# A change to a kernel

A Trainium2 kernel in raw Bass. Each change is traced through the code before it is run; then its result is given, and at the end why.

## The inputs

From the reference program:

~~~python
kernel_name = 'mk_adj_ffn_d2_adj_r2_b71f40'
~~~

The reference program's inputs, by name, type and shape:

~~~text
x: float32 [32, 256, 128]
adj: float32 [32, 256, 256]
L0_gnn_w_se: float32 [3, 128]
L0_gnn_b_se: float32 [3]
L0_gnn_conv1_w: float32 [128, 128, 1]
L0_gnn_bn1_g: float32 [128]
L0_gnn_bn1_b: float32 [128]
L0_gnn_bn1_m: float32 [128]
L0_gnn_bn1_v: float32 [128]
L0_gnn_conv2_w: float32 [128, 128, 17]
L0_gnn_bn2_g: float32 [128]
L0_gnn_bn2_b: float32 [128]
L0_gnn_bn2_m: float32 [128]
L0_gnn_bn2_v: float32 [128]
L0_gnn_w_msg: float32 [128, 128]
L0_gnn_b_msg: float32 [128]
L0_gnn_w_ih: float32 [384, 256]
L0_gnn_b_ih: float32 [384]
L0_gnn_w_hh: float32 [384, 128]
L0_gnn_b_hh: float32 [384]
L0_ffn_W_in: float32 [128, 644]
L0_ffn_conv_w: float32 [384, 4]
L0_ffn_conv_b: float32 [384]
L0_ffn_dt_bias: float32 [4]
L0_ffn_A_log: float32 [4]
L0_ffn_D: float32 [4]
L0_ffn_norm_w: float32 [256]
L0_ffn_W_out: float32 [256, 128]
L0_ffn_W_lin: float32 [128, 128]
L0_ffn_b_lin: float32 [128]
L1_gnn_weight: float32 [128, 128]
L1_gnn_bias: float32 [128]
L1_ffn_router_w: float32 [8, 128]
L1_ffn_w1: float32 [8, 341, 128]
L1_ffn_w2: float32 [8, 128, 341]
L1_ffn_w3: float32 [8, 341, 128]
~~~

## The kernel

This version passes the check below. Parts that the changes do not touch are left out, as marked.

~~~python
from contextlib import ExitStack
import concourse.bass as bass
from concourse import mybir
F32 = mybir.dt.float32
F32R = mybir.dt.float32r
ACT = mybir.ActivationFunctionType
ALU = mybir.AluOpType
AX = mybir.AxisListType
P = 128
BS = 32
N = 256
T = 4
G = 2
S = T * P
STEPS = BS * N // S
NT = STEPS * T
EPS = 1e-5
# ... lines 18 to 20 left out
    def back(self, lag):
        q = self.p - lag
        return Step(self.u + q // self.mod, q % self.mod, self.steps, self.mod)
    def live(self):
        return not isinstance(self.t, int) or 0 <= self.t < self.steps
def run_steps(eng, body, lags, steps=STEPS, mod=2):
    head = lags // mod + 1
    for t in range(mod * head):
        body(Step(t // mod, t % mod, steps, mod))
    with eng.Fori(head, steps // mod) as u:
        for p in range(mod):
            body(Step(u, p, steps, mod))
    for t in range(steps, steps + lags):
        body(Step(t // mod, t % mod, steps, mod))
def need(eng, sem, count):
    if isinstance(count, int) and count <= 0:
        return
    eng.wait_ge(sem, count)
def hold(eng, sem, count):
    need(eng, sem, count)
    if not isinstance(count, int):
        eng.nop(nofuse=True)
class Pair:
    def __init__(self, hi, lo):
        self.hi, self.lo = hi, lo
# ... lines 46 to 48 left out
    pe.matmul(out, lhsT.hi, rhs.hi, start=start, stop=False)
    pe.matmul(out, lhsT.hi, rhs.lo, start=False, stop=False)
    return pe.matmul(out, lhsT.lo, rhs.hi, start=False, stop=stop)
class Phase:
# ... lines 53 to 58 left out
    def sb(self, name, shape, dt=F32):
        return self.ctx.enter_context(self.nc.sbuf_tensor(self.name + name, shape, dt))
    def pair(self, name, shape):
        return Pair(self.sb(name + "_hi", shape, F32R), self.sb(name + "_lo", shape, F32R))
    def psum(self, name, shape):
        return self.ctx.enter_context(self.nc.psum_tensor(self.name + name, shape, F32))
    def sem(self, name):
        self.sems.append(self.nc.alloc_semaphore(name=self.name + name))
        return self.sems[-1]
def column(v):
    return v.rearrange("(p a) -> p a", a=1)
def spread(v, parts=P):
    return bass.AP(v.tensor, v.offset, [[0, parts]] + list(v.ap))
# ... lines 72 to 87 left out
def gnn_phase(nc, x_dram, adjT_dram, adj_dram, w, X, deg, eye):
    TAPS = 17
# ... lines 90 to 92 left out
    MS = M + EVEN - 1
# ... lines 94 to 97 left out
    with ExitStack() as ctx:
        ph = Phase(nc, ctx, "g_")
        sb, pair, sem = ph.sb, ph.pair, ph.sem
# ... lines 101 to 110 left out
        vecs = sb("vecs", [P, 14])
# ... lines 112 to 115 left out
        minus_half = sb("minus_half", [P, 4])
# ... lines 117 to 125 left out
        xs = pair("xs", [P, 2, S])
# ... lines 127 to 129 left out
        hs = pair("hs", [P, G, MS])
# ... lines 131 to 167 left out
        p_z = ph.psum("p_z", [P, S])
# ... lines 169 to 171 left out
        consts = sem("consts")
# ... lines 173 to 189 left out
        ghn_done, gh_ready, r_done, z_done, n_done = (sem(s) for s in ("ghn_done", "gh_ready", "r_done", "z_done", "n_done"))
        tr_ready, tz_ready, rg_ready, u_ready, tn_ready, d_ready, g_ready, hT_ready = (
            sem(s) for s in ("tr_ready", "tz_ready", "rg_ready", "u_ready", "tn_ready", "d_ready", "g_ready", "hT_ready"))
        back_done, x_updated = sem("back_done"), sem("x_updated")
        weights = [(w_lr, w["w_lr"]), (conv1, w["conv1T"]), (w_msg, w["w_msgT"]), (conv2, w["conv2T"]), (w_hh, w["w_hhT"]), (w_ih, w["w_ihT"])]
        FIRST, CONV2 = 3, 3
        stages = [sb(f"stage{k}", [P, dst.hi.shape[1]]) for k, (dst, _) in enumerate(weights)]
        w_in = [sem(f"w_in{k}") for k in range(len(weights))]
# ... lines 198 to 202 left out
            def body(s):
                if s.live():
                    hold(sp, mv_done, T * (s.t - 1))
                    sp.dma_start(X[:, bass.ts(s.t, T), :], x_dram[bass.ts(s.t, T)].rearrange("t p d -> p t d")).then_inc(x_in[s.p], 16)
                    hold(sp, masked, s.t - 1)
                    sp.dma_start(adjT[:, s.p], adjT_dram[bass.ts(s.t, G)].rearrange("g (a m) n -> m g a n", m=P)).then_inc(adj_in[s.p], 16)
                    hold(sp, deg_done, T * (s.t - 1))
                    sp.dma_start(adj[:, s.p], adj_dram[bass.ts(s.t, G)].rearrange("g (a n) m -> n (g a) m", n=P)).then_inc(rows_in[s.p], 16)
                if isinstance(s.t, int) and s.t == 0:
                    sp.dma_start(b_msg[:], spread(w["b_msg"])).then_inc(loaded, 16)
# ... lines 213 to 243 left out
            def body(s):
                a, b = s.back(1), s.back(2)
                if s.live():
                    layer_norm_rstd(pool, s, mv, veps, minus_half, rstd, mv_done, veps_done, rstd_done, xn_ready)
                if a.live():
                    need(pool, t1_ready, a.t + 1)
                    hold(pool, left_ready, a.t)
                    pool.tensor_scalar(t2[:], t1[:], lr_cols[:, 1:2], lr_cols[:, 2:3], ALU.mult, ALU.add).then_inc(t2_ready, 1)
                    pool.wait_ge(t2_ready, a.t + 1)
                    pool.tensor_tensor(q[:], t1[:], t2[:], ALU.mult).then_inc(q_ready, 1)
                    pool.wait_ge(h1_hi_f, 2 * (a.t + 1))
                    pool.tensor_tensor(hsf[:], h1f[:, 1, :, 0:MS], h1f[:, 0, :, 1:1 + MS], ALU.add).then_inc(hs_ready, 1)
                    pool.wait_ge(hs_hi, a.t + 1)
                    need(pool, conv2_done, 2 * a.t)
                    pool.tensor_tensor(hs.lo[:], hsf[:], hs.hi[:].bitcast(F32), ALU.subtract).then_inc(hs_split, 1)
                if b.live():
                    pool.wait_ge(tn_ready, b.t + 1)
                    need(pool, g_ready, b.t)
                    pool.tensor_tensor(xd[:], xf[:, b.p], tn[:], ALU.subtract).then_inc(d_ready, 1)
# ... lines 263 to 430 left out
        def _(pe):
            pe.wait_ge(w_split_first, FIRST)
            pe.wait_ge(bn_ready, 11)
            def body(s):
# ... lines 435 to 506 left out
            run_steps(pe, body, 2)
HEADS = 4
HD = 64
DI = HEADS * HD
# ... lines 511 to 524 stand in the diff
def dt_phase(nc, w, X, XT, table, deg, dinv, next_weights, cum_dram, eye):
    PAIR = 2 * T
    PAIRS = NT // PAIR
    COLS = NT * HEADS
    with ExitStack() as ctx:
        ph = Phase(nc, ctx, "t_")
        sb, sem = ph.sb, ph.sem
        w_dt = sb("w_dt", [P, HEADS])
        b_lin = sb("b_lin", [P, P])
        dt_bias, A_log, A_neg = (sb(s, [P, HEADS]) for s in ("dt_bias", "A_log", "A_neg"))
        upper, ones = sb("upper", [P, P]), sb("ones", [P, P])
        minus_half = sb("minus_half", [P, PAIR])
        eps = sb("eps", [P, 1])
# ... lines 538 to 542 left out
        cum, total = sb("cum", flat), sb("total", flat)
# ... lines 544 to 547 left out
        p_cum, p_total = ph.psum("p_cum", flat), ph.psum("p_total", flat)
# ... lines 549 to 553 left out
        def live(k):
            return 0 <= k < PAIRS
        @block.sync
        def _(sp):
# ... lines 558 to 564 left out
            rows = cum_dram.rearrange("h (c t p) -> c t h p", c=2, p=P)
# ... lines 566 to 571 left out
        def _(pool):
# ... lines 573 to 577 left out
            for k in range(PAIRS + 1):
# ... lines 579 to 585 left out
                if live(b):
# ... lines 587 to 589 left out
                    xt = X[:, b * PAIR:(b + 1) * PAIR, :]
                    pool.tensor_tensor(xt, xt, bb, ALU.add).then_inc(q["biased"], 1)
        @block.scalar
        def _(act):
            act.preload_act_table_set("natural_log_exp_and_others")
            act.wait_ge(q["consts"], 3)
            act.activation(logs[:], deg[:], ACT.Ln, bias=eps[:, 0:1]).then_inc(q["logs_done"], 1)
            act.wait_ge(q["logs_done"], 1)
            act.activation(rough[:], logs[:], ACT.Exp, scale=-0.5).then_inc(q["rough_done"], 1)
            act.wait_ge(q["loaded"], 16 * 5)
            act.activation(A_neg[:], A_log[:], ACT.Exp).then_inc(q["A_ready"], 1)
            for k in range(PAIRS):
                for h in range(2):
                    act.wait_ge(q["xT_done"], 2 * k + h + 1)
                    act.activation(XT[:, (2 * k + h) * S:(2 * k + h + 1) * S], p_xT[k % 2][:, h], ACT.Copy).then_inc(q["XT_ready"], 1)
            act.wait_ge(q["u_ready"], 1)
            act.activation(absu[:], u[:], ACT.Abs).then_inc(q["e_ready"], 1)
            act.wait_ge(q["e_ready"], 1)
            act.activation(e[:], absu[:], ACT.Exp, scale=-1.0).then_inc(q["e_ready"], 1)
# ... lines 609 to 615 stand in the diff
            act.activation(turned[:], p_turned[:], ACT.Copy).then_inc(q["turned_ready"], 1)
        @block.vector
        def _(dve):
            for k in range(PAIRS + 1):
                a = k - 1
                if live(k):
                    need(dve, q["rstd_done"], k - 1)
                    for j in range(PAIR):
                        dve.bn_stats(stats[:, k % 2, j, :], X[:, k * PAIR + j, :]).then_inc(q["stats_done"], 1)
# ... lines 625 to 627 left out
                if live(a):
                    need(dve, q["xT_done"], 2 * (a - 1))
                    dve.wait_ge(q["rstd_done"], a + 1)
                    for j in range(PAIR):
                        dve.tensor_scalar(xn[:, a % 2, j, :], X[:, a * PAIR + j, :], mv[:, a % 2, j, 0:1], rstd[:, a % 2, j:j + 1],
                                          ALU.subtract, ALU.mult).then_inc(q["xn_ready"], 1)
                if k == 2:
                    dve.wait_ge(q["rough_done"], 1)
                    dve.wait_ge(q["consts"], 3)
                    dve.scalar_tensor_tensor(out=vr[:], in0=deg[:], scalar=EPS, in1=rough[:], op0=ALU.add, op1=ALU.mult).then_inc(q["chain"], 1)
# ... lines 638 to 646 left out
            dve.tensor_tensor(u[:], p_dt[:], per_head(dt_bias[:]), ALU.add).then_inc(q["u_ready"], 1)
            dve.wait_ge(q["e_ready"], 3)
            dve.wait_ge(q["u_ready"], 1)
            dve.scalar_tensor_tensor(out=dt[:], in0=u[:], scalar=0.0, in1=l[:], op0=ALU.max, op1=ALU.add).then_inc(q["dt_ready"], 1)
            dve.wait_ge(q["dt_ready"], 1)
# ... lines 652 to 662 stand in the diff
                b = s - 1
                if s < STEPS:
                    k, h = divmod(s, 2)
                    pe.wait_ge(q["xn_ready"], T * (s + 1))
# ... lines 667 to 670 left out
                if b >= 0:
                    if b == 0:
                        pe.wait_ge(q["loaded"], 16 * 5)
                        pe.wait_ge(q["consts"], 3)
                    pe.wait_ge(q["XT_ready"], b + 1)
                    for j in range(T):
                        t = b * T + j
                        last = pe.matmul(p_dt[:, t], XT[:, t * P:(t + 1) * P], w_dt[:], start=True, stop=True)
                    last.then_inc(q["dt_done"], 1)
# ... lines 680 to 974 stand in the diff
TOPK = 2
H = 341
HP = H + 1
CH = [(0, P), (P, P), (2 * P, H - 2 * P)]
PASS = NT + EX
SLOTS = TOPK * PASS
REGION = PASS * P
# ... lines 982 to 985 left out
RES, XN, ROW = 0, P + 4, 2 * P + 4
# ... lines 987 to 989 left out
        return Pair(*(ctx.enter_context(nc.sbuf_tensor(f"{name}_{part}", shape, F32R)) for part in ("hi", "lo")))
    w2 = ctx.enter_context(nc.sbuf_tensor("w2", [P, len(CH), EX, P], F32))
    return pair("w1", [P, EX, HP]), pair("w3", [P, EX, HP]), w2
def dispatch_phase(nc, w, X, dinv, rows, source, words, pad_at, nothing, experts, adjT_dram, sorted_dram, eye):
    ADJ = 5
    XS, AGG, OUT = 1, 2, 3
# ... lines 996 to 999 left out
    PICK, DEST = TAKE, TAKE + 1
    SETS = STEPS + OUT
    KE = TOPK * EX
    END = STEPS + DEST + 1
    w1, w3, w2 = experts
    with ExitStack() as ctx:
        ph = Phase(nc, ctx, "c_")
        sb, sem = ph.sb, ph.sem
        weight, bias = sb("weight", [P, P]), sb("bias", [P, P])
        router, rev = sb("router", [P, EX]), sb("rev", [P, EX])
        before, ones = sb("before", [P, P]), sb("ones", [P, P])
# ... lines 1011 to 1020 left out
        scale, shift = sb("scale", [P, 2, 2, T]), sb("shift", [P, 2, 2, T])
        eps = sb("eps", [P, 1])
        xs = sb("xs", [P, 2, T, P])
# ... lines 1024 to 1050 left out
        weights = [(w["w1T"], w1), (w["w3T"], w3)]
        raw = [wk.lo[:, :, 0:H].bitcast(F32) for _, wk in weights]
        W_STEP = (4, 6)
        def live(s):
            return 0 <= s < STEPS
# ... lines 1056 to 1343 left out
        ph = Phase(nc, ctx, "e_")
        sb, pair, sem = ph.sb, ph.pair, ph.sem
        w1, w3, w2 = experts
        xg = sb("xg", [P, XG, ROW])
        xT = pair("xT", [P, D3, P])
# ... lines 1349 to 1358 left out
        def live(t):
            return 0 <= t < TICKS and t % (PASS + DRAIN) < PASS
# ... lines 1361 to 1475 left out
def build(nc, ins, out_dram, scratch):
    with ExitStack() as ctx:
        X = ctx.enter_context(nc.sbuf_tensor("x_tokens", [P, NT, P], F32))
        eye = ctx.enter_context(nc.sbuf_tensor("eye", [P, P], F32))
        deg, dinv = (ctx.enter_context(nc.sbuf_tensor(name, [P, NT], F32)) for name in ("deg", "dinv"))
        eye_in = ctx.enter_context(nc.semaphore("eye_in"))
        x_dram = ins["x"].rearrange("b (t p) d -> (b t) p d", p=P)
        with nc.Block() as block:
            @block.sync
            def _(sp):
                sp.dma_start(eye[:], ins["eye"]).then_inc(eye_in, 16)
                sp.wait_ge(eye_in, 16)
# ... lines 1488 to 1494 stand in the diff
        pad_at = ctx.enter_context(nc.sbuf_tensor("pad_at", [P, TOPK * EX], I32))
        nothing = ctx.enter_context(nc.sbuf_tensor("nothing", [P, ROW], F32))
        source = ctx.enter_context(nc.sbuf_tensor("source", [P, TOPK, PASS], I32))
        words = ctx.enter_context(nc.sbuf_tensor("words", [P, TOPK, PASS // QUAD], I32))
        rows = ctx.enter_context(nc.sbuf_tensor("rows", [P, NT, ROW], F32))
# ... lines 1500 to 1503 left out
def kernel(x, adj, L0_gnn_w_se, L0_gnn_b_se, L0_gnn_conv1_w, L0_gnn_bn1_g, L0_gnn_bn1_b, L0_gnn_bn1_m, L0_gnn_bn1_v,
# ... lines 1505 to 1511 left out
    def lay(a, *order):
        a = np.asarray(a)
        return np.ascontiguousarray(a.transpose(*order) if order else a)
    lr_const, w_lr = np.zeros((64, 4), np.float32), np.zeros((P, 64), np.float32)
    w_seT, b_se = np.asarray(L0_gnn_w_se).T, np.asarray(L0_gnn_b_se)
    for copy, (left_low, right_low) in enumerate(((0.0, 0.0), (0.0, -1.0), (-1.0, 0.0))):
        for base, low, forms in ((0, left_low, (("s", 0.0, 2.0), ("s", -1.0, 0.0), ("one", 0.0, -1.0))),
                                 (32, right_low, (("s", 0.0, 1.0), ("one", 0.0, 1.0), ("s", 1.0, 0.0)))):
            for form, (of, slope, offset) in enumerate(forms):
                rows = slice(base + 9 * copy + 3 * form, base + 9 * copy + 3 * form + 3)
                lr_const[rows] = np.stack([b_se if of == "s" else np.ones(3), *(np.full(3, v) for v in (slope, offset, low))], axis=1)
                w_lr[:, rows] = w_seT if of == "s" else 0.0
    arrays = {
# ... lines 1525 to 1534 left out
        "w1T": lay(L1_ffn_w1, 2, 0, 1).reshape(P, -1), "w3T": lay(L1_ffn_w3, 2, 0, 1).reshape(P, -1),
        "w2T": lay(L1_ffn_w2, 2, 0, 1).reshape(H, -1), "routerT": lay(L1_ffn_router_w, 1, 0),
        "rev8": np.arange(EX, 0, -1, dtype=np.float32), "before": np.triu(np.ones((P, P), np.float32), 1),
        "slot_no": np.arange(PASS, dtype=np.float32),
        "bases": np.tile(np.arange(EX, dtype=np.float32) * REGION, TOPK),
# ... lines 1540 to 1546 stand in the diff
        "mask": np.concatenate([np.triu(np.ones((P, P), np.float32)), np.ones((P, P), np.float32), np.triu(np.ones((P, P), np.float32))], axis=1),
    }
    nc = bacc.Bacc("TRN2", target_bir_lowering=False, num_devices=1)
    ins = {name: nc.dram_tensor(f"in_{name}", a.shape, F32, kind="ExternalInput").ap() for name, a in arrays.items()}
    out = nc.dram_tensor("out", (BS, N, P), F32, kind="ExternalOutput").ap()
    scratch = {"cum": nc.dram_tensor("cum_scratch", (HEADS, BS * N), F32, kind="Internal").ap(),
               "sorted0": nc.dram_tensor("sorted0_scratch", (ROWS, ROW), F32, kind="Internal").ap(),
               "sorted1": nc.dram_tensor("sorted1_scratch", (ROWS, ROW), F32, kind="Internal").ap()}
# ... lines 1555 to 1557 left out
~~~

## The check

Each version is built for the chip and then run in the instruction-level simulator with its race detector on. The run must end, and the outputs must be finite and agree with the reference within bounds. A version can fail by a data race, a semaphore race, a deadlock, NaN or inf, wrong values, a read of memory that it has not written, or a refusal by the build. The simulator fills memory that was never written with NaN and refuses most reads of bytes that still belong to an earlier tile.

## Change 1, to the kernel above

~~~diff
--- before.py
+++ after.py
@@ -511,14 +511,14 @@
 DS = 64
 XBC = DI + 2 * DS
 TAPS = 4
-HALF_DT, CUM, OFF = 0, 1, 2
+DT, NEG_CUM = 0, 1
 def mamba_weights(nc, ctx, w):
     shapes = {
         "w_in": ([P, DI + XBC], w["W_in_zx"]),
         "w_outT": ([P, DI], w["W_outT"]),
         "w_lin": ([P, P], w["W_lin"]),
         "vecs": ([P, 3 * TAPS + 3 + 2], w["mamba_vecs"]),
-        "half_D": ([P, HEADS], spread(w["D"])),
+        "D": ([P, 2], w["D"]),
         "mask": ([P, 3 * P], w["mask"]),
     }
     return {name: (ctx.enter_context(nc.sbuf_tensor("m_" + name, shape, F32)), src) for name, (shape, src) in shapes.items()}
@@ -609,7 +609,7 @@
             act.wait_ge(q["e_ready"], 2)
             act.activation(l[:], e[:], ACT.Ln, bias=1.0).then_inc(q["e_ready"], 1)
             act.wait_ge(q["dt_ready"], 1)
-            act.activation(table[:, :, HALF_DT], dt[:], ACT.Copy, scale=0.5).then_inc(q["table_ready"], 1)
+            act.activation(table[:, :, DT], dt[:], ACT.Copy).then_inc(q["table_ready"], 1)
             act.wait_ge(q["cum_done"], 2)
             act.activation(total[:], p_total[:], ACT.Copy).then_inc(q["total_ready"], 1)
             act.wait_ge(q["turned_done"], 1)
@@ -652,11 +652,11 @@
             dve.wait_ge(q["A_ready"], 2)
             dve.tensor_tensor(dA[:], dt[:], per_head(A_neg[:]), ALU.mult).then_inc(q["dA_ready"], 1)
             dve.wait_ge(q["cum_done"], 1)
-            dve.tensor_copy(cum[:], p_cum[:]).then_inc(q["cum_ready"], 1)
-            dve.tensor_copy(table[:, :, CUM], p_cum[:]).then_inc(q["table_ready"], 1)
+            dve.tensor_copy(cum[:, 0:NT:2], p_cum[:, 0:NT:2]).then_inc(q["cum_ready"], 1)
             dve.wait_ge(q["total_ready"], 1)
-            dve.wait_ge(q["cum_ready"], 1)
-            dve.tensor_tensor(table[:, :, OFF], total[:], cum[:], ALU.subtract).then_inc(q["table_ready"], 1)
+            dve.tensor_tensor(cum[:, 1:NT:2], p_cum[:, 1:NT:2], total[:, 0:NT:2], ALU.add).then_inc(q["cum_ready"], 1)
+            dve.wait_ge(q["cum_ready"], 2)
+            dve.tensor_scalar(table[:, :, NEG_CUM], cum[:], -1.0, None, ALU.mult).then_inc(q["table_ready"], 1)
         @block.tensor
         def _(pe):
             for s in range(STEPS + 1):
@@ -680,295 +680,223 @@
             pe.wait_ge(q["dA_ready"], 1)
             pe.matmul(p_cum[:], upper[:], dA[:], start=True, stop=True).then_inc(q["cum_done"], 1)
             pe.matmul(p_total[:], ones[:], dA[:], start=True, stop=True).then_inc(q["cum_done"], 1)
-            pe.wait_ge(q["cum_ready"], 1)
+            pe.wait_ge(q["cum_ready"], 2)
             for c in range(2):
                 half = cum[:, c * (NT // 2):(c + 1) * (NT // 2)].rearrange("p t h -> p (t h)")
                 last = pe.transpose(p_turned[:, c], half, eye[:])
             last.then_inc(q["turned_done"], 1)
 def mamba_phase(nc, weights, X, XT, table, cum_dram, eye):
-    CHUNKS = (1, 2, 0)
+    SILU, DEC, W_LAG, Y_LAG, GATED, OUT = 1, 1, 2, 2, 3, 4
     NB = 3 * P
+    BIG = 3.0e38
     with ExitStack() as ctx:
         ph = Phase(nc, ctx, "m_")
         sb, sem = ph.sb, ph.sem
-        w_in, w_outT, w_lin, vecs, half_D, mask = (weights[name][0] for name in ("w_in", "w_outT", "w_lin", "vecs", "half_D", "mask"))
+        w_in, w_outT, w_lin, vecs, D, mask = (weights[name][0] for name in ("w_in", "w_outT", "w_lin", "vecs", "D", "mask"))
         w_out = sb("w_out", [P, 2, P])
-        minus_half = sb("minus_half", [P, T])
-        xT = sb("xT", [P, 2, S])
+        minus_half, ones, eps = sb("minus_half", [P, T]), sb("ones", [P, 1]), sb("eps", [P, 1])
         cum = sb("cum", [P, 2, HEADS, S])
-        tab = sb("tab", [P, 2, T, 3, HEADS])
-        xp = sb("xp", [P, 3, G, TAPS - 1 + N])
         c_ = sb("c", [P, 2, 3, G, N])
-        xs = sb("xs", [P, 2, S])
-        BC = sb("BC", [P, 2, S])
-        Ct = sb("Ct", [DS, S])
-        xh = sb("xh", [P, T, DI])
+        xs = sb("xs", [P, 3, 2, S])
+        zs = sb("zs", [P, 4, 2, S])
+        Bt, Ct = sb("Bt", [DS, 2, S]), sb("Ct", [DS, 2, S])
         xdt = sb("xdt", [P, 2, T, DI])
-        xD = sb("xD", [P, 2, T, DI])
-        Gm = sb("Gm", [P, G, NB])
+        Gm = sb("Gm", [P, 2, G, NB])
         dec = sb("dec", [P, G, HEADS, NB])
         W = sb("W", [P, 2, G, HEADS, NB])
-        zz = sb("zz", [P, 2, T, DI])
-        y1 = sb("y1", [P, T, DI])
-        y2 = sb("y2", [P, 2, T, DI])
-        sq = sb("sq", [P, DI])
-        ss, ms, rs = sb("ss", [P, T]), sb("ms", [P, T]), sb("rs", [P, T])
-        half_rs = sb("half_rs", [P, 2, T])
-        yT = sb("yT", [P, 2, S])
-        p_x0 = ph.psum("p_x0", [P, S])
-        p_x12 = ph.psum("p_x12", [P, 2, S])
-        p_z = ph.psum("p_z", [P, T, DI])
-        p_xh = ph.psum("p_xh", [P, T, DI])
+        y1 = sb("y1", [P, 2, S])
+        y2 = sb("y2", [P, 2, 2, S])
+        sq = sb("sq", [P, 2, S])
+        ms, rs = sb("ms", [P, 2, T]), sb("rs", [P, 2, T])
+        p_x = ph.psum("p_x", [P, 3, S])
+        p_zY = ph.psum("p_zY", [P, 2, S])
+        p_hG = ph.psum("p_hG", [P, 2, S])
         p_o = ph.psum("p_o", [P, S])
-        p_yT = p_xh[:].rearrange("p t d -> p (t d)").rearrange("p (c n) -> p c n", c=2)
-        p_Y = p_x12[:].rearrange("p a b -> p (a b)").rearrange("p (t d) -> p t d", t=T)
-        p_G = (p_o[:, 0:NB], p_x0[:, 0:NB])
-        p_x = (p_x0[:], p_x12[:, 0, :], p_x12[:, 1, :])
-        names = ("Ct_ready consts w2_done w2_ready tab_ready x_done x_taken taps tanh_ready silu_ready z_done tz_ready "
-                 "zz_ready xh_done xh_ready xdt_ready xD_ready G_done Gm_ready diag_ready off_ready dec_ready W_ready Y_done "
-                 "y1_ready y2_ready ss_ready ms_ready rs_ready hrs_ready yT_done yT_ready out_done x_updated")
+        p_xh = p_hG[:].rearrange("p a b -> p (a b)").rearrange("p (t d) -> p t d", t=T)
+        p_ss = p_zY[:, 0, 0:T]
+        names = ("consts w2_done w2_ready x_done first_tap taps z_done zs_ready xs_ready B_ready C_ready xh_done xdt_ready G_done Gm_ready "
+                 "dec_ready W_ready Y_done y1_ready y2_ready sq_ready ss_done ms_ready rs_ready out_done x_updated")
         q = {s: sem(s) for s in names.split()}
-        xT_in, cum_in = ([sem(f"{name}_in{p}") for p in range(2)] for name in ("xT", "cum"))
+        cum_in = [sem(f"cum_in{p}") for p in range(2)]
         block = ctx.enter_context(nc.Block())
+        END = STEPS + OUT
+        def live(s):
+            return 0 <= s < STEPS
         @block.sync
         def _(sp):
-            def body(s):
-                if s.live():
-                    hold(sp, q["z_done"], s.t - 1)
-                    hold(sp, q["diag_ready"], 16 * (s.t - 1))
-                    hold(sp, q["off_ready"], 8 * (s.t - 1))
-                    sp.dma_start(xT[:, s.p], XT[:, bass.ts(s.t, S)]).then_inc(xT_in[s.p], 16)
-                    src = cum_dram[:, bass.ts(s.t, S)]
-                    sp.dma_start(cum[:, s.p], src.partition_broadcast(P)).then_inc(cum_in[s.p], 16)
-            run_steps(sp, body, 1)
+            for s in range(STEPS):
+                need(sp, q["dec_ready"], 16 * (s - 1))
+                sp.dma_start(cum[:, s % 2], cum_dram[:, s * S:(s + 1) * S].partition_broadcast(P)).then_inc(cum_in[s % 2], 16)
         @block.gpsimd
         def _(pool):
             pool.memset(minus_half[:], -0.5).then_inc(q["consts"], 1)
-            pool.memset(xp[:], 0.0).then_inc(q["consts"], 1)
-            pool.tensor_scalar(half_D[:], half_D[:], 0.5, None, ALU.mult).then_inc(q["consts"], 1)
+            pool.memset(ones[:], 1.0).then_inc(q["consts"], 1)
+            pool.memset(eps[:], EPS).then_inc(q["consts"], 1)
             pool.wait_ge(q["consts"], 3)
-            def body(s):
-                m, y = s.back(1), s.back(3)
-                if s.live():
-                    hold(pool, q["dec_ready"], s.t - 1)
-                    hold(pool, q["xdt_ready"], s.t - 1)
-                    pool.tensor_copy(tab[:, s.p], table[:, bass.ts(s.t, T)]).then_inc(q["tab_ready"], 1)
-                if y.live():
-                    need(pool, q["zz_ready"], y.t + 1)
-                    need(pool, q["yT_done"], y.t - 1)
-                    need(pool, q["y1_ready"], y.t + 1)
-                    pool.tensor_tensor(y2[:, y.p], y1[:], zz[:, y.p], ALU.mult).then_inc(q["y2_ready"], 1)
-                if m.live():
-                    need(pool, q["Y_done"], m.t - 1)
-                    need(pool, q["tab_ready"], m.t + 1)
-                    need(pool, q["xh_ready"], m.t + 1)
-                    xh4 = xh[:].rearrange("p t (h d) -> p t h d", h=HEADS)
-                    half_dt = tab[:, m.p, :, HALF_DT, :].rearrange("p t (h a) -> p t h a", a=1).broadcast_to([P, T, HEADS, HD])
-                    pool.tensor_tensor(xdt[:, m.p].rearrange("p t (h d) -> p t h d", h=HEADS), xh4, half_dt, ALU.mult).then_inc(q["xdt_ready"], 1)
-                    need(pool, q["y1_ready"], m.t - 1)
-                    for j in range(T):
-                        hD = half_D[:].rearrange("p (h a) -> p h a", a=1).broadcast_to([P, HEADS, HD])
-                        pool.tensor_tensor(xD[:, m.p, j].rearrange("p (h d) -> p h d", h=HEADS), xh4[:, j], hD, ALU.mult).then_inc(q["xD_ready"], 1)
-                    need(pool, q["dec_ready"], m.t + 1)
-                    need(pool, q["Gm_ready"], 2 * (m.t + 1))
-                    g1 = Gm[:, 1].rearrange("p (a n) -> p a n", a=1).broadcast_to([P, HEADS, NB])
-                    pool.tensor_tensor(W[:, m.p, 1], dec[:, 1], g1, ALU.mult).then_inc(q["W_ready"], 1)
-                if y.live():
-                    need(pool, q["rs_ready"], y.t)
-                    hold(pool, q["ss_ready"], T * (y.t + 1))
-                    pool.tensor_scalar(ms[:], ss[:], 1.0 / (4 * DI), EPS, ALU.mult, ALU.add).then_inc(q["ms_ready"], 1)
-                    need(pool, q["hrs_ready"], y.t)
-                    need(pool, q["ms_ready"], y.t + 1)
-                    pool.tensor_tensor(rs[:], ms[:], minus_half[:], ALU.pow).then_inc(q["rs_ready"], 1)
-                    need(pool, q["x_updated"], T * (y.t - 1))
-                    hold(pool, q["rs_ready"], y.t + 1)
-                    pool.tensor_scalar(half_rs[:, y.p], rs[:], 0.5, None, ALU.mult).then_inc(q["hrs_ready"], 1)
-            run_steps(pool, body, 3)
+            for s in range(STEPS):
+                need(pool, q["x_updated"], T * (s - 1))
+                pool.wait_ge(q["ms_ready"], s + 1)
+                pool.tensor_tensor(rs[:, s % 2], ms[:, s % 2], minus_half[:], ALU.pow).then_inc(q["rs_ready"], 1)
         @block.scalar
         def _(act):
-            act.preload_act_table(ACT.Exp)
+            act.preload_act_table(ACT.Silu)
             act.wait_ge(q["consts"], 3)
             act.wait_ge(q["w2_done"], 1)
             for k in range(2):
-                act.activation(w_out[:, k, :], p_z[:, k, 0:P], ACT.Copy, scale=vecs[:, 15 + k:16 + k]).then_inc(q["w2_ready"], 1)
-            def body(s):
-                m, y, o = s.back(1), s.back(3), s.back(4)
-                if o.live():
-                    need(act, q["out_done"], o.t)
-                    need(act, q["yT_done"], o.t + 1)
-                    act.activation(yT[:], p_yT, ACT.Copy).then_inc(q["yT_ready"], 1)
-                if m.live():
-                    need(act, q["G_done"], m.t)
-                    need(act, q["silu_ready"], 2 * m.t + 1)
-                    act.activation(Ct[:], BC[DS:P, m.p, :], ACT.Copy).then_inc(q["Ct_ready"], 1)
-                if s.live():
-                    need(act, q["silu_ready"], 2 * (s.t - 1))
-                    need(act, q["taps"], 9 * s.t)
-                    for i, k in enumerate(CHUNKS):
-                        act.wait_ge(q["x_done"], 3 * s.t + i + 1)
-                        px = p_x[k].rearrange("p (g n) -> p g n", g=G)
-                        act.activation(xp[:, k, :, TAPS - 1:], px, ACT.Copy).then_inc(q["x_taken"], 1)
+                act.activation(w_out[:, k, :], p_zY[:, k, 0:P], ACT.Copy, scale=vecs[:, 15 + k:16 + k]).then_inc(q["w2_ready"], 1)
+            for i in range(END):
+                s, d, y, o = i, i - DEC, i - GATED, i - OUT
+                if live(d):
+                    cc = c_[:, d % 2].rearrange("p k g n -> p k (g n)")
+                    act.wait_ge(q["taps"], 9 * (d + 1))
+                    need(act, q["y1_ready"], 2 * (d - 2))
+                    need(act, q["xh_done"], d - 2)
+                    act.activation(xs[:, d % 3], cc[:, 0:2], ACT.Silu).then_inc(q["xs_ready"], 1)
+                    need(act, q["G_done"], d - 1)
+                    act.activation(Bt[:, d % 2], cc[0:DS, 2], ACT.Silu).then_inc(q["B_ready"], 1)
+                    act.activation(Ct[:, d % 2], cc[DS:P, 2], ACT.Silu).then_inc(q["C_ready"], 1)
+                if live(s):
+                    need(act, q["C_ready"], s - 1)
+                    for k in range(3):
+                        act.wait_ge(q["x_done"], 3 * s + k + 1)
                         last_tap = k * TAPS + TAPS - 1
-                        act.activation(c_[:, s.p, k], px, ACT.Identity, scale=vecs[:, last_tap:last_tap + 1],
-                                       bias=vecs[:, 3 * TAPS + k:3 * TAPS + k + 1]).then_inc(q["x_taken"], 1)
-                if m.live():
-                    act.wait_ge(cum_in[m.p], 16 * (m.u + 1))
-                    need(act, q["W_ready"], 2 * m.t)
-                    act.wait_ge(q["tab_ready"], m.t + 1)
+                        act.activation(c_[:, s % 2, k], p_x[:, k].rearrange("p (g n) -> p g n", g=G), ACT.Identity, scale=vecs[:, last_tap:last_tap + 1],
+                                       bias=vecs[:, 3 * TAPS + k:3 * TAPS + k + 1]).then_inc(q["first_tap"], 1)
+                    act.wait_ge(q["z_done"], s + 1)
+                    need(act, q["y2_ready"], s - 3)
+                    act.activation(zs[:, s % 4], p_zY[:], ACT.Silu).then_inc(q["zs_ready"], 1)
+                if live(o):
+                    act.wait_ge(q["ss_done"], o + 1)
+                    need(act, q["rs_ready"], o - 1)
+                    act.activation(ms[:, o % 2], p_ss, ACT.Identity, scale=1.0 / DI, bias=eps[:, 0:1]).then_inc(q["ms_ready"], 1)
+                if live(d):
+                    act.wait_ge(cum_in[d % 2], 16 * (d // 2 + 1))
+                    need(act, q["W_ready"], 2 * d)
                     for g in range(G):
                         for h in range(HEADS):
-                            act.activation(dec[:, g, h, P:2 * P], cum[:, m.p, h, g * N + P:(g + 1) * N], ACT.Exp,
-                                           bias=tab[:, m.p, 2 * g, OFF, h:h + 1]).then_inc(q["off_ready"], 1)
-                    act.wait_ge(q["diag_ready"], 16 * (m.t + 1))
-                    diag = dec[:].rearrange("p g h (b n) -> p (g h) b n", b=3)[:, :, 0:3:2, :]
-                    act.activation(diag, diag, ACT.Exp).then_inc(q["dec_ready"], 1)
-                    need(act, q["z_done"], m.t + 1)
-                    need(act, q["y2_ready"], m.t - 1)
-                    act.activation(zz[:, m.p], p_z[:], ACT.Tanh, scale=0.5).then_inc(q["tz_ready"], 1)
-                    need(act, q["xdt_ready"], m.t)
-                    need(act, q["xD_ready"], T * m.t)
-                    need(act, q["xh_done"], m.t + 1)
-                    act.activation(xh[:], p_xh[:], ACT.Copy).then_inc(q["xh_ready"], 1)
-                if y.live():
-                    need(act, q["ms_ready"], y.t)
-                    need(act, q["y2_ready"], y.t + 1)
-                    for j in range(T):
-                        need(act, q["ss_ready"], T * y.t + j)
-                        act.activation(sq[:], y2[:, y.p, j], ACT.Square, accum_out=ss[:, j:j + 1]).then_inc(q["ss_ready"], 1)
-                if s.live():
-                    need(act, q["xh_done"], s.t)
-                    need(act, q["G_done"], s.t - 1)
-                    act.wait_ge(q["taps"], 9 * (s.t + 1))
-                    cc = c_[:, s.p].rearrange("p k g n -> p k (g n)")
-                    act.activation(BC[:, s.p], cc[:, 2], ACT.Tanh, scale=0.5).then_inc(q["tanh_ready"], 1)
-                    act.activation(xs[:], cc[:, 0:2], ACT.Tanh, scale=0.5).then_inc(q["tanh_ready"], 1)
-            run_steps(act, body, 4)
+                            for lo, hi, b in ((0, N, 0), (N, NB, 1)):
+                                l0 = g * N + b * P
+                                act.activation(dec[:, g, h, lo:hi], cum[:, d % 2, h, l0:l0 + hi - lo], ACT.Exp,
+                                               bias=table[:, d * T + 2 * g + b, NEG_CUM, h:h + 1]).then_inc(q["dec_ready"], 1)
+                if live(y):
+                    need(act, q["ss_done"], y)
+                    act.wait_ge(q["y2_ready"], y + 1)
+                    act.activation(sq[:], y2[:, y % 2], ACT.Square).then_inc(q["sq_ready"], 1)
         @block.vector
         def _(dve):
-            dve.wait_ge(q["consts"], 3)
-            def body(s):
-                m, v, o = s.back(1), s.back(2), s.back(4)
-                if m.live():
-                    dve.wait_ge(cum_in[m.p], 16 * (m.u + 1))
-                    need(dve, q["W_ready"], 2 * m.t)
-                    dve.wait_ge(q["tab_ready"], m.t + 1)
+            for i in range(END):
+                s, d, v, y, o = i, i - DEC, i - W_LAG, i - GATED, i - OUT
+                if live(y):
+                    dve.wait_ge(q["Y_done"], y + 1)
+                    dve.wait_ge(q["xs_ready"], y + 1)
+                    need(dve, q["y2_ready"], y)
+                    for k in range(2):
+                        dve.scalar_tensor_tensor(out=y1[:, k], in0=xs[:, y % 3, k], scalar=D[:, k:k + 1], in1=p_zY[:, k], op0=ALU.mult, op1=ALU.add).then_inc(q["y1_ready"], 1)
+                if live(v):
+                    dve.wait_ge(q["dec_ready"], 16 * (v + 1))
+                    dve.wait_ge(q["Gm_ready"], 2 * (v + 1))
+                    need(dve, q["Y_done"], v - 1)
                     for g in range(G):
-                        for b in range(2):
-                            for h in range(HEADS):
-                                l0 = g * N + b * P
-                                dve.tensor_scalar(dec[:, g, h, 2 * b * P:(2 * b + 1) * P], cum[:, m.p, h, l0:l0 + P],
-                                                  tab[:, m.p, 2 * g + b, CUM, h:h + 1], 0.0, ALU.subtract, ALU.min).then_inc(q["diag_ready"], 1)
-                if o.live():
-                    need(dve, q["hrs_ready"], o.t + 1)
-                    dve.wait_ge(q["out_done"], o.t + 1)
-                    for j in range(T):
-                        xt = X[:, o.t * T + j, :]
-                        dve.scalar_tensor_tensor(out=xt, in0=p_o[:, j * P:(j + 1) * P], scalar=half_rs[:, o.p, j:j + 1], in1=xt,
+                        gm = Gm[:, v % 2, g].rearrange("p (a n) -> p a n", a=1).broadcast_to([P, HEADS, NB])
+                        dve.scalar_tensor_tensor(out=W[:, v % 2, g], in0=dec[:, g], scalar=BIG, in1=gm, op0=ALU.min, op1=ALU.mult).then_inc(q["W_ready"], 1)
+                if live(y):
+                    dve.wait_ge(q["y1_ready"], 2 * (y + 1))
+                    dve.wait_ge(q["zs_ready"], y + 1)
+                    need(dve, q["out_done"], y - 1)
+                    need(dve, q["sq_ready"], y - 1)
+                    dve.tensor_tensor(y2[:, y % 2], y1[:], zs[:, y % 4], ALU.mult).then_inc(q["y2_ready"], 1)
+                if live(d):
+                    dve.wait_ge(q["xh_done"], d + 1)
+                    need(dve, q["Y_done"], d - 1)
+                    dt = table[:, d * T:(d + 1) * T, DT].rearrange("p t (h a) -> p t h a", a=1).broadcast_to([P, T, HEADS, HD])
+                    dve.tensor_tensor(xdt[:, d % 2].rearrange("p t (h e) -> p t h e", h=HEADS), p_xh.rearrange("p t (h e) -> p t h e", h=HEADS), dt, ALU.mult).then_inc(q["xdt_ready"], 1)
+                if live(s):
+                    for tap in range(TAPS - 1):
+                        shift = TAPS - 1 - tap
+                        for k in range(3):
+                            if tap == 0:
+                                dve.wait_ge(q["first_tap"], 3 * s + k + 1)
+                            else:
+                                dve.wait_ge(q["taps"], 9 * s + 3 * (tap - 1) + k + 1)
+                            out = c_[:, s % 2, k, :, shift:]
+                            x = p_x[:, k].rearrange("p (g n) -> p g n", g=G)[:, :, 0:N - shift]
+                            dve.scalar_tensor_tensor(out=out, in0=x, scalar=vecs[:, k * TAPS + tap:k * TAPS + tap + 1], in1=out, op0=ALU.mult, op1=ALU.add).then_inc(q["taps"], 1)
+                if live(d):
+                    dve.wait_ge(q["G_done"], d + 1)
+                    need(dve, q["W_ready"], 2 * (d - 1))
+                    for g in range(G):
+                        dve.tensor_tensor(Gm[:, d % 2, g], p_hG[:, g, 0:NB], mask[:], ALU.mult).then_inc(q["Gm_ready"], 1)
+                if live(o):
+                    dve.wait_ge(q["rs_ready"], o + 1)
+                    dve.wait_ge(q["out_done"], o + 1)
+                    for j in range(T):
+                        xt = X[:, o * T + j, :]
+                        dve.scalar_tensor_tensor(out=xt, in0=p_o[:, j * P:(j + 1) * P], scalar=rs[:, o % 2, j:j + 1], in1=xt,
                                                  op0=ALU.mult, op1=ALU.add).then_inc(q["x_updated"], 1)
-                if s.live():
-                    for n, tap in enumerate(range(TAPS - 1)):
-                        for i, k in enumerate(CHUNKS):
-                            if n == 0:
-                                dve.wait_ge(q["x_taken"], 6 * s.t + 2 * (i + 1))
-                            else:
-                                dve.wait_ge(q["taps"], 9 * s.t + 3 * (n - 1) + i + 1)
-                            dve.scalar_tensor_tensor(out=c_[:, s.p, k], in0=xp[:, k, :, tap:tap + N], scalar=vecs[:, k * TAPS + tap:k * TAPS + tap + 1],
-                                                     in1=c_[:, s.p, k], op0=ALU.mult, op1=ALU.add).then_inc(q["taps"], 1)
-                if m.live():
-                    dve.wait_ge(q["tz_ready"], m.t + 1)
-                    dve.scalar_tensor_tensor(out=zz[:, m.p].rearrange("p t d -> p (t d)"), in0=zz[:, m.p].rearrange("p t d -> p (t d)"), scalar=1.0,
-                                             in1=p_z[:].rearrange("p t d -> p (t d)"), op0=ALU.add, op1=ALU.mult).then_inc(q["zz_ready"], 1)
-                    need(dve, q["W_ready"], 2 * m.t)
-                    dve.wait_ge(q["G_done"], m.t + 1)
-                    for g in range(G):
-                        dve.scalar_tensor_tensor(out=Gm[:, g], in0=p_G[g], scalar=0.25, in1=mask[:], op0=ALU.mult, op1=ALU.mult).then_inc(q["Gm_ready"], 1)
-                    dve.wait_ge(q["dec_ready"], m.t + 1)
-                    need(dve, q["Y_done"], m.t - 1)
-                    dve.wait_ge(q["Gm_ready"], 2 * m.t + 1)
-                    g0 = Gm[:, 0].rearrange("p (a n) -> p a n", a=1).broadcast_to([P, HEADS, NB])
-                    dve.tensor_tensor(W[:, m.p, 0], dec[:, 0], g0, ALU.mult).then_inc(q["W_ready"], 1)
-                if v.live():
-                    need(dve, q["xD_ready"], T * (v.t + 1))
-                    need(dve, q["y2_ready"], v.t)
-                    need(dve, q["Y_done"], v.t + 1)
-                    dve.tensor_tensor(y1[:], p_Y, xD[:, v.p], ALU.add).then_inc(q["y1_ready"], 1)
-                if s.live():
-                    cc = c_[:, s.p].rearrange("p k g n -> p k (g n)")
-                    for k, (v_, c) in enumerate(((BC[:, s.p], cc[:, 2]), (xs[:], cc[:, 0:2]))):
-                        dve.wait_ge(q["tanh_ready"], 2 * s.t + k + 1)
-                        dve.scalar_tensor_tensor(out=v_, in0=v_, scalar=1.0, in1=c, op0=ALU.add, op1=ALU.mult).then_inc(q["silu_ready"], 1)
-            run_steps(dve, body, 4)
         @block.tensor
         def _(pe):
             for k in range(2):
-                last = pe.matmul(p_z[:, k, 0:P], w_outT[:, k * P:(k + 1) * P], w_lin[:], start=True, stop=True)
+                last = pe.matmul(p_zY[:, k, 0:P], w_outT[:, k * P:(k + 1) * P], w_lin[:], start=True, stop=True)
             last.then_inc(q["w2_done"], 1)
             pe.wait_ge(q["w2_ready"], 2)
-            def body(s):
-                m, v, o = s.back(1), s.back(2), s.back(4)
-                if o.live():
-                    if v.live():
-                        need(pe, q["xh_ready"], o.t + 3)
-                    need(pe, q["yT_ready"], o.t)
-                    need(pe, q["y2_ready"], o.t + 1)
+            pe.wait_ge(q["consts"], 3)
+            for i in range(END):
+                s, d, v, o = i, i - DEC, i - Y_LAG, i - OUT
+                if live(s):
+                    xT = XT[:, s * S:(s + 1) * S]
+                    need(pe, q["taps"], 9 * s)
+                    need(pe, q["first_tap"], 3 * s)
+                    for k in range(3):
+                        pe.matmul(p_x[:, k], w_in[:, DI + k * P:DI + (k + 1) * P], xT, start=True, stop=True).then_inc(q["x_done"], 1)
+                    need(pe, q["y1_ready"], 2 * (s - 2))
                     for k in range(2):
-                        for j in range(T):
-                            last = pe.transpose(p_yT[:, k, j * P:(j + 1) * P], y2[:, o.p, j, k * P:(k + 1) * P], eye[:])
-                    last.then_inc(q["yT_done"], 1)
-                if m.live():
-                    need(pe, q["zz_ready"], m.t)
-                    for j in range(T):
-                        last = pe.matmul(p_z[:, j, :], xT[:, m.p, j * P:(j + 1) * P], w_in[:, 0:DI], start=True, stop=True)
+                        last = pe.matmul(p_zY[:, k], w_in[:, k * P:(k + 1) * P], xT, start=True, stop=True)
                     last.then_inc(q["z_done"], 1)
-                if o.live():
-                    if v.live():
-                        need(pe, q["Gm_ready"], 2 * (o.t + 3))
-                    if not m.live():
-                        need(pe, q["x_updated"], T * o.t)
-                    pe.wait_ge(q["yT_ready"], o.t + 1)
+                if live(d):
+                    need(pe, q["Gm_ready"], 2 * d)
+                    pe.wait_ge(q["xs_ready"], d + 1)
                     for j in range(T):
                         for k in range(2):
-                            last = pe.matmul(p_o[:, j * P:(j + 1) * P], yT[:, k, j * P:(j + 1) * P], w_out[:, k, :], start=k == 0, stop=k == 1)
+                            last = pe.transpose(p_xh[:, j, k * P:(k + 1) * P], xs[:, d % 3, k, j * P:(j + 1) * P], eye[:])
+                    last.then_inc(q["xh_done"], 1)
+                if live(o):
+                    need(pe, q["x_updated"], T * o)
+                    pe.wait_ge(q["y2_ready"], o + 1)
+                    for j in range(T):
+                        for k in range(2):
+                            last = pe.matmul(p_o[:, j * P:(j + 1) * P], y2[:, o % 2, k, j * P:(j + 1) * P], w_out[:, k, :], start=k == 0, stop=k == 1)
                     last.then_inc(q["out_done"], 1)
-                if s.live():
-                    need(pe, q["Gm_ready"], 2 * (s.t - 1))
-                    need(pe, q["y1_ready"], s.t - 2)
-                    need(pe, q["x_taken"], 6 * s.t)
-                    pe.wait_ge(xT_in[s.p], 16 * (s.u + 1))
-                    for k in CHUNKS:
-                        pe.matmul(p_x[k], w_in[:, DI + k * P:DI + (k + 1) * P], xT[:, s.p], start=True, stop=True).then_inc(q["x_done"], 1)
-                if m.live():
-                    need(pe, q["yT_ready"], m.t - 2)
-                    pe.wait_ge(q["silu_ready"], 2 * (m.t + 1))
+                    pe.wait_ge(q["zs_ready"], min(s + 1, STEPS))
+                    need(pe, q["y1_ready"], 2 * min(s - 2, STEPS))
+                    pe.wait_ge(q["sq_ready"], o + 1)
                     for j in range(T):
                         for k in range(2):
-                            last = pe.transpose(p_xh[:, j, k * P:(k + 1) * P], xs[:, k, j * P:(j + 1) * P], eye[:])
-                    last.then_inc(q["xh_done"], 1)
-                if v.live():
-                    if s.live():
-                        pe.wait_ge(q["x_taken"], 6 * s.t + 4)
-                    need(pe, q["y1_ready"], v.t)
-                    pe.wait_ge(q["W_ready"], 2 * (v.t + 1))
-                    pe.wait_ge(q["xdt_ready"], v.t + 1)
+                            last = pe.matmul(p_ss[:, j:j + 1], sq[:, k, j * P:(j + 1) * P], ones[:], start=k == 0, stop=k == 1)
+                    last.then_inc(q["ss_done"], 1)
+                if live(d):
+                    pe.wait_ge(q["xdt_ready"], d + 1)
+                    pe.wait_ge(q["B_ready"], d + 1)
+                    pe.wait_ge(q["C_ready"], d + 1)
+                    for g in range(G):
+                        l0 = g * N
+                        pe.matmul(p_hG[:, g, 0:N], Bt[:, d % 2, l0:l0 + P], Ct[:, d % 2, l0:l0 + N], start=True, stop=True)
+                        last = pe.matmul(p_hG[:, g, N:NB], Bt[:, d % 2, l0 + P:l0 + N], Ct[:, d % 2, l0 + P:l0 + N], start=True, stop=True)
+                    last.then_inc(q["G_done"], 1)
+                if live(v):
+                    pe.wait_ge(q["zs_ready"], min(s + 1, STEPS))
+                    need(pe, q["y1_ready"], 2 * (v - 0))
+                    if live(o):
+                        pe.wait_ge(q["ms_ready"], o + 1)
+                    pe.wait_ge(q["W_ready"], 2 * (v + 1))
+                    pe.wait_ge(q["xdt_ready"], v + 1)
                     for g in range(G):
                         for h in range(HEADS):
+                            k, p0 = h // 2, h % 2 * HD
                             hs = slice(h * HD, (h + 1) * HD)
-                            Wh = W[:, v.p, g, h]
-                            pe.matmul(p_Y[:, 2 * g, hs], Wh[:, 0:P], xdt[:, v.p, 2 * g, hs], start=True, stop=True)
-                            pe.matmul(p_Y[:, 2 * g + 1, hs], Wh[:, P:2 * P], xdt[:, v.p, 2 * g, hs], start=True, stop=False)
-                            last = pe.matmul(p_Y[:, 2 * g + 1, hs], Wh[:, 2 * P:NB], xdt[:, v.p, 2 * g + 1, hs], start=False, stop=True)
+                            l0 = g * N
+                            pe.matmul(p_zY[p0:p0 + HD, k, l0:l0 + N], xdt[:, v % 2, 2 * g, hs], W[:, v % 2, g, h, 0:N], start=True, stop=False)
+                            last = pe.matmul(p_zY[p0:p0 + HD, k, l0 + P:l0 + N], xdt[:, v % 2, 2 * g + 1, hs], W[:, v % 2, g, h, N:NB], start=False, stop=True)
                     last.then_inc(q["Y_done"], 1)
-                if m.live():
-                    need(pe, q["x_updated"], T * (m.t - 2))
-                    need(pe, q["Ct_ready"], m.t + 1)
-                    if s.live():
-                        pe.wait_ge(q["x_taken"], 6 * (s.t + 1))
-                    for g in range(G):
-                        l0 = g * N
-                        pe.matmul(p_G[g][:, 0:N], BC[0:DS, m.p, l0:l0 + P], Ct[:, l0:l0 + N], start=True, stop=True)
-                        last = pe.matmul(p_G[g][:, N:NB], BC[0:DS, m.p, l0 + P:l0 + N], Ct[:, l0 + P:l0 + N], start=True, stop=True)
-                    last.then_inc(q["G_done"], 1)
-            run_steps(pe, body, 4)
 BF16 = mybir.dt.bfloat16
 I32 = mybir.dt.int32
 EX = 8
@@ -1488,7 +1416,7 @@
         gnn_phase(nc, x_dram, ins["adjT"], ins["adj"], ins, X, deg, eye)
         with ExitStack() as table_ctx:
             XT = table_ctx.enter_context(nc.sbuf_tensor("xT_all", [P, NT * P], F32))
-            table = table_ctx.enter_context(nc.sbuf_tensor("table", [P, NT, 3, HEADS], F32))
+            table = table_ctx.enter_context(nc.sbuf_tensor("table", [P, NT, 2, HEADS], F32))
             weights = mamba_weights(nc, table_ctx, ins)
             dt_phase(nc, ins, X, XT, table, deg, dinv, weights, scratch["cum"], eye)
             mamba_phase(nc, weights, X, XT, table, scratch["cum"], eye)
@@ -1540,7 +1468,7 @@
         "restart": np.tile(np.array([0.0] + [1.0] * 8, np.float32), TOPK * EX),
         "gcn_w": lay(L1_gnn_weight), "gcn_b": lay(L1_gnn_bias),
         "W_in_zx": lay(np.asarray(L0_ffn_W_in)[:, :DI + XBC]), "W_dt": lay(np.asarray(L0_ffn_W_in)[:, DI + XBC:]),
-        "dt_bias": lay(L0_ffn_dt_bias), "A_log": lay(L0_ffn_A_log), "D": lay(L0_ffn_D), "b_lin": lay(L0_ffn_b_lin),
+        "dt_bias": lay(L0_ffn_dt_bias), "A_log": lay(L0_ffn_A_log), "D": lay(np.repeat(np.asarray(L0_ffn_D), HD).reshape(2, P), 1, 0), "b_lin": lay(L0_ffn_b_lin),
         "W_outT": lay(L0_ffn_W_out, 1, 0), "W_lin": lay(L0_ffn_W_lin),
         "mamba_vecs": np.concatenate([np.asarray(L0_ffn_conv_w).reshape(3, P, TAPS).transpose(1, 0, 2).reshape(P, -1),
                                       np.asarray(L0_ffn_conv_b).reshape(3, P).T, np.asarray(L0_ffn_norm_w).reshape(2, P).T], axis=1),
~~~

### Trace

1. Hunks in order.
   - Constants: `DT, NEG_CUM = 0, 1` replace three table columns; weight `half_D` becomes `D` [P,2].
   - dt phase, scalar: the table now holds dt, not dt/2.
   - dt phase, vector: `cum` is built in two halves (even tiles, odd tiles plus total), then `NEG_CUM`; `table_ready` gets 2 increments instead of 3.
   - dt phase, tensor: transposes wait `cum_ready` 2.
   - mamba_phase: rewritten, unrolled over 20 trips, feature-major z and y, native Silu, new PSUM layout (p_x 3, p_zY 2, p_hG 2, p_o 1), new semaphores and rings.
   - build: `table` is [P,64,2,4].
   - inputs: `D` is repeated per head, as [P,2].

2. dt phase. `cum[:, 0:NT:2]` and `cum[:, 1:NT:2]` cover all 64 tiles. N=256 is two tiles, so adding `total[:, 0:NT:2]` to odd tiles makes a 256-token running sum. `total` is awaited through `total_ready` 1. The reads by `tensor_scalar` and the PE transposes follow `cum_ready` 2, so both halves are written. The tensor_tensor has one PSUM input, p_cum; total is in SBUF. No printed line waits on `table_ready`, so its lower count strands nothing visible; some dt lines are left out.

3. Is there space? Bytes per partition outside the phase: X 32768, eye 512, deg and dinv 512, XT 32768, table 2048, weights 2560+1024+512+68+8+1536=5708; 74316 in all. Inside: w_out 1024, cum 16384, c 12288, xs 12288, zs 16384, Bt and Ct 8192, xdt 8192, Gm 6144, dec 12288, W 24576, y1 4096, y2 8192, sq 4096, small 88; 134232. The total is 208548 against about 212992 (the Trainium skill's SBUF page: about 208 KiB usable), and the old phase's larger buffers came to about 136.6 KB. It fits by about 4,200 bytes. PSUM is 3+2+2+1=8 banks, exactly full.

4. Arithmetic. `D[p,k]` is the head of feature k*128+p, matching `xs[:, y % 3, k]`. Conv: the last tap is the Identity pass, and tap t writes `c_[..., shift:]` from `0:N - shift`, per sequence, so it is causal. Full Silu removes the 0.5, 0.25 and 1/(4 DI) factors together. Y: `xdt` [s,64] against `W` [s,l] gives [feature,l]; columns 0:256 take block 0, and columns 128:256 add block 1 from `N:NB`. The mask (triu, ones, triu) matches those columns. The values agree.

5. Accumulation bits. In bank k, head h owns two quadrants at p0=0 or 64. Each start matmul writes 256 columns, then the second adds on 128 columns already set. The next start in that region is g=1, after g=0 has finished; the PSUM page says start clears bits, not data. The first 128 columns get no later stop matmul, but the page says `last_mm` has no observable effect. p_ss finishes each column's k=0,1 pair before the next start. This closes.

6. Does p_zY collide? PE order in a trip is z(s), ss(o), Y(v). At i=5: z(5) waits `y1_ready` 6, so Y(2) has been read. ss(1) waits `zs_ready` 6, `y1_ready` 6 and `sq_ready` 2. Y(3) waits `ms_ready` 2, so p_ss has been read. At i=18 v=16 is not live, so that ms wait is missing before ss(15) at i=19. There `need(pe, q["x_updated"], T * o)` requires 60, which follows rs(14), which follows ms(14). That line closes it.

7. p_hG: xh(d) waits `Gm_ready` 2*d, so the previous Gm reads are done; G(d) waits `xdt_ready` d+1, so xh has been read. p_x: PE waits `taps` 9*s and `first_tap` 3*s; vector starts on bank k only after `first_tap` 3*s+k+1, so scalar and vector never share the bank. p_o waits `x_updated` T*o.

8. Rings.
   - xs slot d%3: reused after `y1_ready` 2(d-2) and `xh_done` d-2, covering d-3.
   - zs slot s%4: `y2_ready` s-3 covers s-4.
   - Bt, Ct: `G_done` d-1 covers d-2.
   - c: `C_ready` s-1 covers s-2, and `taps` were awaited there.
   - W and xdt: `Y_done` minus two.
   - Gm: `W_ready` 2(d-1).
   - y2: `out_done` y-1 and `sq_ready` y-1.
   - sq: `ss_done` y. dec: `W_ready` 2*d.
   - ms: `rs_ready` o-1. rs: `x_updated` T*(s-1).
   - cum: `dec_ready` 16*(s-1) is all of step s-2, with 2*4*2=16 increments per step.

   Each count names the last reader of the slot. The two cum semaphores cannot be met early, since a refill waits for dec of s-2.

9. Can trips block each other? Take i=5.
   - Vector y1(2) needs Y(2) from PE trip 4, and W(3) needs dec(3) from scalar trip 4; both are free.
   - y2(2) needs zs(2), out(0) and sq(0), all older.
   - xdt(4) needs xh(4): PE x(5), z(5) after y1(2), then xs(4), which scalar makes first from taps of trip 4.
   - taps(5) need first_tap(5), which needs x(5) and older work.
   - Gm(4) needs G(4), after out(1) and ss(1); ss(1) needs zs(5), whose z(5) is out.
   - Scalar ms(1) needs ss(1); dec(4) needs W(3); sq(2) needs y2(2), and ss(1) is done.
   - PE Y(3) needs ms(1) and W(3). Vector's x update needs rs(1).

   No cycle forms. First trips skip nonpositive counts. At i=16 and 17 `min(s + 1, STEPS)` gives 16; at i=18 `y1_ready` is 32, reached by y=15 on vector trip 18. The tail drains at i=19.

10. Legality. Ct is written from partitions 64:128 to 0:64, as the old Ct copy did, with aligned starts. Matmul outputs at partition 64 with M=64 sit on a column tile. scalar_tensor_tensor takes at most one PSUM tensor input. `ones` is waited through `consts` 3 by PE and `eps` by scalar. Every key of `q` is in `names`. ScalarE alternates Silu and Exp; the Trainium skill's ScalarE page says the back end places a table load before each activation needing one.

11. Can overflow give NaN? The old code clamped the exponent at 0. Now, where l < s, `Exp` of a positive difference may reach inf in `dec`. The W op applies `min` with 3.0e38 first, then multiplies by `gm`, which is exactly 0 there: 0, not NaN. Valid entries have exponents at most 0. An inf could exist in `dec` only, never read unclamped. Whether the check objects to an intermediate inf is not shown; this stays the main doubt.

12. No certain fault was found. The riskiest access is the triple use of p_zY, closed by `zs_ready`, `y1_ready`, `ms_ready`, and at the end by `x_updated`. The residual risk ranks as transient inf in `dec` first, then an unseen PSUM group rule. The forecast is a pass.

Verdict before the run: it passes the check (chance of passing: 70 in 100).

### Result

The version failed with a data race.

~~~text
PsumBankConflict: PSUM bank conflict (core 0): PE WRITE(m_p_zY) and the earlier Activation READ(m_p_zY) both use PSUM bank 3, partitions 0-31, and nothing orders them: the earlier instruction is Activation instruction #412 and engine PE is only synchronized with Activation instructions through #411.
Prior Instruction I-3119 : ACT Activation wait:S[m_z_done]>=1 out=[dt.float32@m_zs_set:[[4096, 128], [1, 1024]]] in=[dt.float32@m_p_zY_set:[[1024, 128], [1, 1024]], 0, 1, 0] func=ActivationFunctionType.Silu  update:S[m_zs_ready]++1
Current Instruction I-4493 :  PE Matmult out=[dt.float32@m_p_zY_set:[[1024, 128], [1, 512]]] in=[dt.float32@xT_all_set+512:[[8192, 128], [1, 512]], dt.float32@m_w_in_set:[[640, 128], [1, 128]]] start_tensor_calc=True stop_tensor_calc=True tile_size=(128, 128) tile_position=(0, 0) 
~~~

## Trying a fix

The message sets the PE matmul of z, writing `p_zY` in bank 3, against the earlier Silu read by Activation #412; PE is synchronized only through #411. The earlier read is `zs(0)`, since it waits `z_done` 1, and the writer reads `xT_all` at offset 512, so it is `z(1)`. Before `z(1)`, PE waits `taps` 9 and `first_tap` 3; ScalarE issues `first_tap(0)` before `zs(0)`, and `y1_ready` is asked for -2, so it is skipped. `z(2)` asks for 0 and has the same gap behind `zs(1)`. From `z(3)` on, `Y(s - 3)` has waited `zs_ready` s and closes it. The change's rewritten z block set this off. A repair must make `z(s)` follow `zs(s - 1)`; one wait on `zs_ready` s there covers both openings.

~~~diff
--- before.py
+++ after.py
@@ -849,4 +849,5 @@
                     for k in range(3):
                         pe.matmul(p_x[:, k], w_in[:, DI + k * P:DI + (k + 1) * P], xT, start=True, stop=True).then_inc(q["x_done"], 1)
+                    need(pe, q["zs_ready"], s)
                     need(pe, q["y1_ready"], 2 * (s - 2))
                     for k in range(2):
~~~

`zs_ready` s is reached by `zs(s - 1)` on scalar trip s - 1, which needs only `z(s - 1)`, its taps and older work, so no cycle forms. From s = 3 the wait was already implied. No buffer grows. What remains open is what the first stop hid: infinity in `dec` ahead of the clamp, and the Y groups whose first 128 columns get no stop. The other printed counts on `p_zY`, `p_hG`, `p_x` and `p_o` close, so a pass is likelier. Chance of passing: 77 in 100.

The patched version produced NaN or inf.

~~~text
NonfiniteError: dt.float32@m_cum_set:[[4096, 128], [1, 256]]_acted has 8128 nonfinite elements, 24.8046875%
~~~

### A second try, on top of the first

The first fault is gone: no conflict on `p_zY` is reported, and another fault that it hid now shows. The message names 8128 nonfinite elements for an operand viewed on `m_cum` with 256 columns, the first `Exp` slice of a head. 8128 is 128 * 127 / 2, the strict triangle of one diagonal block where l < s. There `cum` falls along l, so the exponent `cum[l] - cum[s]` is positive and overflows. Step 11 named this doubt; the `min` with `BIG` in W comes after the `Exp`, and the check stops at the `Exp`. The change set it off by dropping the clamp at 0 ahead of `Exp`. A repair must supply that clamp on both diagonal blocks. VectorE can add `NEG_CUM` and take the minimum with 0, leaving layouts and the `dec_ready` counts unchanged.

~~~diff
--- before.py
+++ after.py
@@ -716,5 +716,5 @@
         p_ss = p_zY[:, 0, 0:T]
         names = ("consts w2_done w2_ready x_done first_tap taps z_done zs_ready xs_ready B_ready C_ready xh_done xdt_ready G_done Gm_ready "
-                 "dec_ready W_ready Y_done y1_ready y2_ready sq_ready ss_done ms_ready rs_ready out_done x_updated")
+                 "arg_ready dec_ready W_ready Y_done y1_ready y2_ready sq_ready ss_done ms_ready rs_ready out_done x_updated")
         q = {s: sem(s) for s in names.split()}
         cum_in = [sem(f"cum_in{p}") for p in range(2)]
@@ -771,12 +771,10 @@
                     act.activation(ms[:, o % 2], p_ss, ACT.Identity, scale=1.0 / DI, bias=eps[:, 0:1]).then_inc(q["ms_ready"], 1)
                 if live(d):
-                    act.wait_ge(cum_in[d % 2], 16 * (d // 2 + 1))
+                    act.wait_ge(q["arg_ready"], 16 * (d + 1))
                     need(act, q["W_ready"], 2 * d)
                     for g in range(G):
                         for h in range(HEADS):
-                            for lo, hi, b in ((0, N, 0), (N, NB, 1)):
-                                l0 = g * N + b * P
-                                act.activation(dec[:, g, h, lo:hi], cum[:, d % 2, h, l0:l0 + hi - lo], ACT.Exp,
-                                               bias=table[:, d * T + 2 * g + b, NEG_CUM, h:h + 1]).then_inc(q["dec_ready"], 1)
+                            for lo, hi in ((0, N), (N, NB)):
+                                act.activation(dec[:, g, h, lo:hi], dec[:, g, h, lo:hi], ACT.Exp).then_inc(q["dec_ready"], 1)
                 if live(y):
                     need(act, q["ss_done"], y)
@@ -800,4 +798,13 @@
                         gm = Gm[:, v % 2, g].rearrange("p (a n) -> p a n", a=1).broadcast_to([P, HEADS, NB])
                         dve.scalar_tensor_tensor(out=W[:, v % 2, g], in0=dec[:, g], scalar=BIG, in1=gm, op0=ALU.min, op1=ALU.mult).then_inc(q["W_ready"], 1)
+                if live(d):
+                    dve.wait_ge(cum_in[d % 2], 16 * (d // 2 + 1))
+                    need(dve, q["W_ready"], 2 * d)
+                    for g in range(G):
+                        for h in range(HEADS):
+                            for lo, hi, b in ((0, N, 0), (N, NB, 1)):
+                                l0 = g * N + b * P
+                                dve.tensor_scalar(dec[:, g, h, lo:hi], cum[:, d % 2, h, l0:l0 + hi - lo],
+                                                  table[:, d * T + 2 * g + b, NEG_CUM, h:h + 1], 0.0, ALU.add, ALU.min).then_inc(q["arg_ready"], 1)
                 if live(y):
                     dve.wait_ge(q["y1_ready"], 2 * (y + 1))
~~~

Every exponent is now at most 0, so `Exp` gives at most 1 and no infinity; valid entries keep their values. Each step adds 16 to `arg_ready`, which ScalarE awaits before `Exp`, so `dec_ready` still releases `cum` after its last reader. VectorE rewrites `dec` only after `W_ready` 2 * d, reached just before in the same trip, so no cycle forms. One semaphore and no buffer is added. Later values and the PSUM groups of Y remain untested, yet a pass is likelier. Chance of passing: 82 in 100.

The patched version passed the check.

The pass confirms both patches together; the patched version was not run on a chip. The second run no longer reported the bank conflict at z(1); that the added `zs_ready` wait also covers z(2) rests on the passing run. The last patch keeps infinity out of `dec`. It gives up the part of the change that formed the exponent inside ScalarE's `Exp` through `bias`: VectorE again issues 16 `tensor_scalar` operations per step. It also clamps the off-diagonal block, which needed none, and leaves the `min` with `BIG` redundant.

## Why change 1 failed

Two rules decide the case. The first comes from the Trainium skill's PSUM page: a PE write and a ScalarE read of one bank and quadrant must be ordered. Before the change, `need(pe, q["zz_ready"], m.t)` stood before the `p_z` matmuls and gave that order.

An overlap on a chip would raise `PSUM_COLLISION`. Seven tap operations follow the last Identity of step 0 (tap 0 of k=2, then taps 1 and 2) before PE may go on, so the Silu probably ends first; harm is possible but unshown.

The second rule comes from the check, and the second run shows its reach: an activation result must be finite even where a later operation would clamp and mask it. Before the change, `0.0, ALU.subtract, ALU.min` bounded the diagonal exponents ahead of `Exp`. By the code, `min` with `BIG` and the zero mask would turn such an infinity into 0, so wrong output values from it are unshown. The last patch is therefore needed for the check on the result of `Exp`, not for any output value shown to be wrong.

The trace in hindsight. Step 6 went wrong. It asked whether `p_zY` collides but began at i=5, where Y(2) of trip 4 has already waited `zs_ready` 5 and `y1_ready` asks 6. It took the steady state for the start-up. Listing the waits of z(1) by hand would have shown none that the Silu raises.

Step 9 touched the place with "First trips skip nonpositive counts" but tested it only for blocking, not for the ordering those skipped waits should give. Step 12 then named `p_zY` the riskiest access and called it closed by `zs_ready`, which z(1) and z(2) did not wait on before the first patch.

Step 11 found the second fault's mechanism, and the second run turned its doubt into a failure. Its account of the later clamp holds, but the check judges the result of `Exp` before that clamp. The patched version bounds the exponent first.

Step 3's total of 208548 bytes holds.

To carry over. When a PSUM bank is reused across an unrolled pipeline, trace each reuse of the start-up trips with every nonpositive `need` count struck out, and require that the remaining waits, directly or through other engines, can be met only after the bank's last access by another engine has completed. A count raised by an earlier instruction of that engine is not enough. Where a check rejects infinities in intermediate results, bound an exponent before `Exp`, not its result afterwards.
